# A change to a kernel

A Trainium2 kernel in raw Bass. Each change is traced through the code before it is run; then its result is given, and at the end why.

## The inputs

From the reference program:

~~~python
kernel_name = 'mk_seq_preln_d1_jaxref_r8_c625b3'
~~~

The reference program's inputs, by name, type and shape:

~~~text
L0_attn_x: float32 [4, 1024, 256]
L0_attn_Wqa: float32 [256, 64]
L0_attn_Wqb: float32 [64, 3072]
L0_attn_Wkva: float32 [256, 128]
L0_attn_Wkvb: float32 [64, 4096]
L0_attn_Wout: float32 [2048, 256]
L0_ffn_gate_w: float32 [64, 256]
L0_ffn_mask_up_w: float32 [8, 256, 8]
L0_ffn_gate_proj_w: float32 [8, 176, 256]
L0_ffn_up_proj_w: float32 [8, 176, 256]
L0_ffn_down_proj_w: float32 [8, 256, 176]
L0_ffn_inv_map: int32 [8, 8]
~~~

## The kernel

This version passes the check below. Parts that the changes do not touch are left out, as marked.

~~~python
import numpy as np
import concourse.bass as bass
from concourse import mybir
from contextlib import ExitStack
F32 = mybir.dt.float32
F32R = mybir.dt.float32r
BF16 = mybir.dt.bfloat16
I32 = mybir.dt.int32
ALU = mybir.AluOpType
ACT = mybir.ActivationFunctionType
AX = mybir.AxisListType
B, N, D = 4, 1024, 256
H, NOPE, VD, ROPE = 16, 128, 128, 64
QH = NOPE + ROPE
RANK = 64
P = 128
KC = D // P
NT = N // P
PAIRS = H // 2
SCALE = 1.0 / np.sqrt(QH)
EPS = 1e-5
NEG = -3.0e38
G, GS, I, E, TOPK = 8, 8, 176, 64, 8
# ... lines 24 to 29 stand in the diff
POFF = [[sum(PW[c][:j]) for j in range(4)] for c in range(NC2)]
PBUF = sum(PW[1])
# ... lines 32 to 36 left out
WQ = 2 * P
def mm(nc, out, lhsT, rhs, start, stop):
    return nc.tensor.matmul(out, lhsT, rhs, start=start, stop=stop, skip_group_check=True)
# ... lines 40 to 48 left out
def attention_prepare(nc, t, ins):
    with ExitStack() as ctx:
        def sb(name, shape, dt=F32):
            return ctx.enter_context(nc.sbuf_tensor(name, shape, dt))
        def sem(name):
            return ctx.enter_context(nc.semaphore(name))
# ... lines 55 to 59 left out
        xTh, xTl = sb("xTh", [P, 2, KC, N], F32R), sb("xTl", [P, 2, KC, N], F32R)
        rot1, rot2 = t.rot1, sb("p_rot2", [64, NC2, QC])
        stats, aggr = sb("stats", [P, B, NT, 6]), sb("aggr", [P, 2, NT, 2])
# ... lines 63 to 124 left out
        HEADS = list(range(4, H)) + [0, 1, 2, 3]
# ... lines 126 to 158 left out
        def before(b, n=1):
# ... lines 160 to 271 left out
            def products(x):
                i = x[1]
                w = heads[:, i, :]
                pe.wait_ge(heads_loaded[i // 4], 32)
                mm(nc, ps[:, bank(x), 0:RANK], w[:, 0:P], w[:, P:P + RANK], True, True)
                return mm(nc, ps[:, bank(x), RANK:RANK + D], w[:, P + RANK:], wout[:, HEADS[i], :], True, True)
# ... lines 278 to 403 left out
        def _(pool):
            def scale(x):
                _, b, g = x
                n, at = COUNT[x], (slice(None), b % 2, slice(4 * g, 4 * g + 4))
# ... lines 408 to 425 left out
            job = {"scale_ready": scale, "k_added": key_sum, "k_low": key_low}
            nc.gpsimd.memset(minus_half[:], -0.5)
# ... lines 428 to 437 stand in the diff
    t.hl_sign, t.eid = sb("hl_sign", [P, 2]), sb("eid", [P, 2])
    t.inv_raw = sb("inv_raw", [P, t.words * E], I32)
    t.inv_f, t.inv_n, t.onehot = sb("inv_f", [P, E]), sb("inv_n", [P, E]), sb("onehot", [P, 2, E])
    t.x2 = [sb("x2_0", [P, HT, D])]
    t.stats, t.aggr, t.rstd = sb("f_stats", [P, HT, 6]), sb("f_aggr", [P, HT, 2]), sb("f_rstd", [P, HT])
# ... lines 443 to 449 stand in the diff
    t.xn_first, t.xn_others = t.early_xn.rearrange("p (t d) -> p t d", d=D), t.cosT[:].rearrange("p (t d) -> p t d", d=D)
    t.sst = t.rot1[:].rearrange("p a (m s) -> p (a m) s", s=32)
    t.xTh, t.xTl, t.sT = t.qh, t.ql, t.xq
    t.gu_loaded = [sem(f"experts_{q}_loaded") for q in range(2)]
# ... lines 454 to 457 left out
    t.xn_ready, t.xT_ps, t.xT_h, t.xT_l = sem("f_xn_ready"), sem("f_xT_ps"), sem("f_xT_h"), sem("f_xT_l")
    t.lg_ps, t.lg_sub, t.lg_exp, t.w_sel = sem("logits_ps"), sem("logits_shifted"), sem("logits_exp"), sem("w_selected")
    t.wT_ps, t.wT_sb = sem("wselT_ps"), sem("wselT_sb")
    t.fl_ps, t.fl_sub, t.fl_exp = sem("flat_ps"), sem("flat_shifted"), sem("flat_exp")
    t.soft_rdy, t.sT_ps, t.sT_rdy = sem("soft_ready"), sem("sT_ps"), sem("sT_ready")
# ... lines 463 to 515 stand in the diff
    nc.sync.dma_start(t.x2[0][:], t.x2_dram.rearrange("b (t p) d -> b p t d", p=P)[0][:, 0:HT, :])\
        .then_inc(t.x2_loaded[0], 16)
    nc.sync.dma_start(t.gw_raw[:], ins["gate_w"]).then_inc(t.r_loaded, 16)
    nc.sync.dma_start(t.hl_sign[:], ins["hl_sign"]).then_inc(t.r_loaded, 16)
    nc.sync.dma_start(t.eid[:], ins["eid"]).then_inc(t.r_loaded, 16)
    nc.sync.dma_start(t.inv_raw[:], ins["inv_map"].partition_broadcast(P)).then_inc(t.r_loaded, 16)
def router_weights_high(nc, t):
    nc.scalar.wait_ge(t.r_loaded, 16 * 4)
    nc.scalar.copy(t.gw[:, :, 0, :], t.gw_raw[:]).then_inc(t.gw_h, 1)
# ... lines 525 to 527 left out
def router_tensor(nc, t, H, part, bank):
    pe = nc.tensor
    if part in (0, 1):
# ... lines 531 to 572 left out
def router_scalar(nc, t, H, part, bank):
    act = nc.scalar
    if part in (0, 1):
        act.wait_ge(t.xT_ps, 2 * H + part + 1)
        act.copy(t.xTh[:, part, half_cols(H)], bank).then_inc(t.xT_h, 1)
    elif part == 2:
        act.wait_ge(t.lg_sub, H + 1)
        act.activation(t.sc, t.lg, ACT.Exp).then_inc(t.lg_exp, 1)
    elif part == 3:
        act.wait_ge(t.wT_ps, H + 1)
        act.copy(t.wselT[:].rearrange("p a n -> p (a n)"), bank[:, 0:HT // 2 * P]).then_inc(t.wT_sb, 1)
    elif part == 4:
        act.wait_ge(t.fl_sub, H + 1)
        act.activation(t.sc, t.lg, ACT.Exp).then_inc(t.fl_exp, 1)
    else:
        act.wait_ge(t.sT_ps, 2 * H + part - 4)
        act.copy(t.sT[:, part - 5, half_cols(H)], bank).then_inc(t.sT_rdy, 1)
def router_vector(nc, t, H, part, bank):
    dve = nc.vector
    def step(ins_):
        t.steps += 1
        ins_.then_inc(t.chain, 1)
        dve.wait_ge(t.chain, t.steps)
# ... lines 596 to 608 left out
    elif part in (1, 2):
# ... lines 610 to 618 left out
        step(dve.tensor_reduce(out=t.r1[:], in_=t.lg, axis=AX.X, op=ALU.max))
# ... lines 620 to 622 left out
        step(dve.tensor_reduce(out=t.r1[:], in_=t.sc, axis=AX.X, op=ALU.add))
# ... lines 624 to 628 left out
    elif part == 5:
# ... lines 630 to 633 left out
        dve.tensor_tensor(t.wsel, t.sc, t.rest, ALU.subtract).then_inc(t.w_sel, 1)
    elif part == 6:
# ... lines 636 to 642 stand in the diff
        dve.tensor_tensor(lgf, lgf, t.r8[:].unsqueeze(2).to_broadcast([P, HT * G, GS]), ALU.subtract)\
            .then_inc(t.fl_sub, 1)
# ... lines 645 to 647 left out
        step(dve.tensor_reduce(out=t.r8[:], in_=scf, axis=AX.X, op=ALU.add))
# ... lines 649 to 657 left out
def router_experts(nc, t):
    dve = nc.vector
    def step(ins_):
        t.steps += 1
        ins_.then_inc(t.chain, 1)
        dve.wait_ge(t.chain, t.steps)
# ... lines 664 to 669 left out
def router_root(nc, t, H):
    pool = nc.gpsimd
    pool.wait_ge(t.st2, HT * (H + 1))
    pool.tensor_scalar(t.vareps[:], t.aggr[:, :, 1], EPS, None, ALU.add).then_inc(t.ve, 1)
    pool.wait_ge(t.ve, H + 1)
    pool.tensor_tensor(t.rstd[:], t.vareps[:], t.minus_half[:], ALU.pow).then_inc(t.rs, 1)
def router_norm(nc, t, H, i):
    nc.gpsimd.wait_ge(t.rs, H + 1)
    to = t.xn_others if H else t.xn_first
    nc.gpsimd.tensor_scalar(to[:, i, :], t.x2[H % 3][:, i, :], t.aggr[:, i, 0:1], t.rstd[:, i:i + 1], ALU.subtract,
                            ALU.mult).then_inc(t.xn_ready, 1)
def attention(nc, t, ins):
    with ExitStack() as ctx:
        def sb(name, shape, dt=F32):
            return ctx.enter_context(nc.sbuf_tensor(name, shape, dt))
        def sem(name):
            return ctx.enter_context(nc.semaphore(name))
        qh, ql, rot1, mask = t.qh, t.ql, t.rot1, t.mask
# ... lines 688 to 698 left out
        banks = ctx.enter_context(nc.psum_tensor("aps", [P, 8, 512], F32))
# ... lines 700 to 717 left out
        y_ps, y_added = sem("y_ps"), sem("y_added")
# ... lines 719 to 751 left out
        def O(c):
            return ("o", c)
        def OHIGH(c):
            return ("ohigh", c)
        def OLOW(c):
            return ("olow", c)
        def ACC(c, i):
            return ("acc", c, i)
# ... lines 760 to 798 left out
                      S(1, 0, 0): 2}
        AFTER_EXPERTS = [x for x in VECTOR if x[0] == "max" and x[1] == 1][2]
# ... lines 801 to 816 stand in the diff
            return banks[:, BANK_LAST[R(part)], :]
        def age(x):
# ... lines 819 to 842 left out
        SS = [x for x in TENSOR if x[0] == "s"]
        COUNT, KINDS = {}, {}
# ... lines 845 to 851 stand in the diff
            return COUNT[x, r]
        def of(kind, x):
# ... lines 854 to 904 left out
        def _(sp):
# ... lines 906 to 945 left out
            def after_job(r, n):
# ... lines 947 to 969 left out
                if r == LAST - PAIRS:
                    if n == 1:
                        sp.wait_ge(x2_stored, 64)
                        load_router(nc, t, ins)
                    if n == 4:
# ... lines 975 to 982 stand in the diff
                if r == 0:
                    sp.wait_ge(t.values_stored, 32)
# ... lines 985 to 999 left out
                if r == LAST - 1:
                    queries_of_second_half(LAST - 2)
                    load_experts(nc, t, ins, 0, slice(2, 3))
                    sp.wait_ge(pv_done, last_of("p", 0, LAST - 1))
                    sp.dma_start(t.x2[1][:], x2_v[0][:, HT:2 * HT, :]).then_inc(t.x2_loaded[1], 16)
                    sp.dma_start(t.mu4[:], ins["mask_up_w"]).then_inc(t.mu_loaded, 16)
# ... lines 1006 to 1011 stand in the diff
        @block.tensor
        def _(pe):
            def run(r):
                def banks_free(x):
                    for y, rr in bank_users(x, r):
                        if y[0] == "s":
                            pe.wait_ge(e_done, count(of("exp", y), rr))
                        elif y[0] == "q":
                            pe.wait_ge(q_raw, count(of("raw", y), rr))
# ... lines 1021 to 1078 left out
                def y_job(x):
# ... lines 1080 to 1083 left out
                    for k in range(2):
                        tok = slice((4 * c + 2 * i + k) * P, (4 * c + 2 * i + k + 1) * P)
# ... lines 1086 to 1088 left out
                    last.then_inc(y_ps, 1)
                def router_job(x):
                    part = x[1]
                    if part in (0, 1):
# ... lines 1093 to 1099 stand in the diff
                for x in tensor_body(r):
                    job[x[0]](x)
# ... lines 1102 to 1104 left out
        def _(act):
            def run(r):
# ... lines 1107 to 1121 left out
                def exp_job(x):
                    _, c, a, j = x
                    w, at = PW[c][j], at_of(S(c, a, j), r)
# ... lines 1125 to 1160 left out
        def _(dve):
            def run(r):
# ... lines 1163 to 1229 left out
                job = {"max": max_job, "tr": turn_job, "inv": inv_job, "o": o_job, "acc": acc_job,
# ... lines 1231 to 1242 left out
        def _(pool):
            def run(r):
                def rot_job(x):
                    rotate(nc.gpsimd, x, r)
                def low_job(x):
                    query_low(nc.gpsimd, x, r)
                def olow_job(x):
                    _, c = x
                    cols = slice(c * QC, (c + 1) * QC)
                    pool.wait_ge(o_high, count(OHIGH(c), r))
                    nc.gpsimd.tensor_tensor(ol[:, cols], o32[:, c, :], oh[:, cols].bitcast(F32),
                                            ALU.subtract).then_inc(o_low, 1)
                def stats_job(x):
# ... lines 1256 to 1262 stand in the diff
                        pool.wait_ge(q_ps, max(at_pair(Q(1, a), LAST - PAIRS - 1) for a in range(2)))
                        router_root(nc, t, 0)
                        for i in range(HT):
                            router_norm(nc, t, 0, i)
            nc.gpsimd.memset(mask[:, 0:N - P], 0.0).then_inc(mask_cleared, 1)
            nc.gpsimd.memset(t.minus_half[:], -0.5)
# ... lines 1269 to 1310 stand in the diff
                first = H % 2 * HT
                return v[H // 2][:, first + tiles.start:first + tiles.stop, :]
            def load(H):
                sp.dma_start(x2[H % 3][:], half(x2_v, H)).then_inc(x_loaded[H % 3], 16)
# ... lines 1315 to 1546 stand in the diff
    with ExitStack() as ctx:
        t = Shared()
        t.wq_dram = nc.dram_tensor("wq_scratch", [PAIRS, P, 2, WQ], F32, kind="Internal").ap()
# ... lines 1550 to 1555 stand in the diff
            return ctx.enter_context(nc.sbuf_tensor(name, shape, dt))
        def sem(name):
            return ctx.enter_context(nc.semaphore(name))
        with nc.sbuf_tensor("raw_numbers", [P, 10 * N], F32) as raw:
# ... lines 1560 to 1565 left out
        t.kTh, t.kTl = shared("kTh", [P, 2, N], F32R), shared("kTl", [P, 2, N], F32R)
        t.xq, t.v32 = shared("xq", [P, 2, N], F32R), shared("v32", [P, 2, NT, RANK])
        t.cosT, t.mask, t.rot1 = shared("cosT", [P, N]), shared("mask_row", [P, N]), shared("rot1", [P, 2, QC])
        router_state(t, ins, shared, sem)
        t.values_stored = sem("values_stored")
        with ExitStack() as at:
            def sb(name, shape, dt=F32):
                return at.enter_context(nc.sbuf_tensor(name, shape, dt))
            with nc.sbuf_tensor("raw_third", [P, 2 * WQ], F32) as raw:
# ... lines 1575 to 1596 left out
def kernel(L0_attn_x, L0_attn_Wqa, L0_attn_Wqb, L0_attn_Wkva, L0_attn_Wkvb, L0_attn_Wout, L0_ffn_gate_w,
# ... lines 1598 to 1601 left out
    arrays = {"x": L0_attn_x, "Wqa": L0_attn_Wqa, "Wqb": L0_attn_Wqb, "Wkva": L0_attn_Wkva, "Wkvb": L0_attn_Wkvb,
              "Wout": L0_attn_Wout, "gate_w": L0_ffn_gate_w, "mask_up_w": L0_ffn_mask_up_w,
              "gate_proj_w": L0_ffn_gate_proj_w, "up_proj_w": L0_ffn_up_proj_w, "down_proj_w": L0_ffn_down_proj_w}
    arrays = {k: np.asarray(v) for k, v in arrays.items()}
# ... lines 1606 to 1613 left out
    rope = wqb[:, :, NOPE:].reshape(RANK, PAIRS, 2, ROPE // 2, 2).transpose(0, 1, 2, 4, 3).reshape(RANK, PAIRS, 2, ROPE)
# ... lines 1615 to 1623 stand in the diff
    arrays = {k: np.ascontiguousarray(v) for k, v in arrays.items()}
    arrays["inv_map"] = np.ascontiguousarray(L0_ffn_inv_map).reshape(-1).view(np.int32)
    arrays.update(constants())
    ins, feed = {}, {}
    for k, v in arrays.items():
        ins[k] = nc.dram_tensor(f"in_{k}", v.shape, mybir.dt.from_np(v.dtype), kind="ExternalInput").ap()
# ... lines 1630 to 1634 left out
~~~

## The check

Each version is built for the chip and then run in the instruction-level simulator with its race detector on. The run must end, and the outputs must be finite and agree with the reference within bounds. A version can fail by a data race, a semaphore race, a deadlock, NaN or inf, wrong values, a read of memory that it has not written, or a refusal by the build. The simulator fills memory that was never written with NaN and refuses most reads of bytes that still belong to an earlier tile.

## Change 1, to the kernel above

~~~diff
--- before.py
+++ after.py
@@ -24,6 +24,7 @@
 GI = G * I
 MC = GI // P
 GU = 2 * I
+GB = 2 * P
 QC = 512
 NC2 = N // QC
 PW = [[(4 * c + j + 1) * P for j in range(4)] for c in range(NC2)]
@@ -428,10 +429,18 @@
             for x in POOL:
                 job[x[0]](x).then_inc(DONE[x[0]], 1)
 HT, HN = NT // 2, N // 2
-PIECES = [(0, 1024), (1024, 2048), (2048, 2560), (2560, KC * 4 * GU)]
-FIRST_QUAD, SECOND_QUAD = (0, 2, 1, 3), (1, 0, 2, 3)
+WORDS = [5 * KC * GB, 6 * KC * GB]
+PIECES = [[(a, min(a + (1024 if a < 2048 else 512), w)) for a in (0, 1024, 2048, 2560) if a < w] for w in WORDS]
+FIRST_QUAD, SECOND_QUAD = (0, 2, 1), (1, 0, 2, 3)
+MIXED = {4: [(0, slice(0, 48), P), (1, slice(48, 96), P), (2, slice(96, P), P)],
+         5: [(2, slice(0, 16), 160), (3, slice(16, 64), P), (4, slice(64, 112), P), (5, slice(112, P), P)],
+         10: [(5, slice(0, 32), 144), (6, slice(32, 80), P), (7, slice(80, P), P)]}
+MEMBERS = [MIXED.get(m, [(m if m < 4 else m - 2, slice(0, P), 0)]) for m in range(MC)]
+SOFT = [[(0, m)] for m in range(5)] + [[(0, 5), (1, 5)]] + [[(1, m)] for m in range(5)]
+DIMS = [g * I + first + r for members in MEMBERS for g, rows, first in members for r in range(rows.stop - rows.start)]
+MASK_WORDS = 448
 EARLY_AT = 2 * 2 * WQ + N + 2 * PAIRS * D
-EARLY_WORDS = 4 * KC * 4 * GU + 2 * HT * D + KC * G * 4 * GS + 5 * GU
+EARLY_WORDS = 2 * sum(WORDS) + 2 * HT * D + KC * G * 4 * GS + 3 * MASK_WORDS
 def router_state(t, ins, sb, sem):
     t.words = ins["inv_map"].shape[0] // E
     t.gw_raw, t.gw = sb("gw_raw", [P, KC, E]), sb("gw_high_low", [P, KC, 2, E], F32R)
@@ -443,7 +452,7 @@
     t.vareps, t.minus_half = sb("f_vareps", [P, HT]), sb("minus_half", [P, HT])
     t.r1, t.r8, t.top = sb("r1", [P, HT]), sb("r8", [P, HT * G]), sb("top", [P, HT, 8])
     t.wselT, t.soft_h = sb("wselT", [P, 2, P]), sb("soft_h", [P, HT * G, GS], F32R)
-    t.mass = sb("mass", [P, 2, HT, G])
+    t.mass, t.massT = sb("mass", [P, 2, G * HT]), sb("mass_turned", [P, G * HT])
     t.spot_v, t.spot_s = Spots(sb("f_spot_v", [1, 64])), sb("f_spot_s", [1, 2])
     t.lg, t.sc, t.rest, t.wsel = (t.mask[:, k * HT * E:(k + 1) * HT * E].rearrange("p (t e) -> p t e", e=E)
                                   for k in range(4))
@@ -463,53 +472,81 @@
     t.first_high, t.first_low = sem("first_quad_high"), sem("first_quad_low")
     t.mu_loaded, t.x2_stored = sem("mask_up_loaded"), sem("x2_stored")
     t.mw_ps, t.mw_h, t.mw_signed, t.mw_rdy = sem("mw_ps"), sem("mw_high"), sem("mw_signed"), sem("mw_ready")
+    t.mw_zero, t.mass_turned, t.mass_kept = sem("mw_zero"), sem("mass_turned"), sem("mass_kept")
+    t.mwz = [[t.kTh[:, q, GB * n:GB * n + GB] for n in range(4)] + [t.kTl[:, q, GB * n:GB * n + GB] for n in range(2)]
+             for q in range(2)]
 def early_experts(nc, t):
     with ExitStack() as ctx:
         def sb(name, shape, dt=F32):
             return ctx.enter_context(nc.sbuf_tensor(name, shape, dt))
         t.wth, t.wtl = [], []
         t.x2.append(sb("x2_1", [P, HT, D]))
-        t.mu4, t.mws = sb("mu4", [P, KC, G, 4 * GS]), sb("mws", [P, GU])
+        t.mu4, t.mws = sb("mu4", [P, KC, G, 4 * GS]), sb("mws", [P, MASK_WORDS])
         for q in range(2):
-            t.wth.append(sb(f"wth_{q}", [P, KC * 4 * GU], F32R))
-            t.wtl.append(sb(f"wtl_{q}", [P, KC * 4 * GU], F32R))
+            t.wth.append(sb(f"wth_{q}", [P, WORDS[q]], F32R))
+            t.wtl.append(sb(f"wtl_{q}", [P, WORDS[q]], F32R))
         t.x2.append(sb("x2_2", [P, HT, D]))
-        t.mwh, t.mw = sb("mwh", [P, 2, GU], F32R), sb("mw", [P, 2, GU], F32R)
+        t.mwh = sb("mwh", [P, 2, MASK_WORDS], F32R)
     t.raw[0].append(t.raw_third)
-    for q in range(2):
-        t.raw[q].append(t.v32[:, q].rearrange("p t c -> p (t c)")[:, 0:PIECES[3][1] - PIECES[3][0]])
+    t.raw[1].append(t.v32[:, 1].rearrange("p t c -> p (t c)"))
 def half_cols(H):
     return slice(H % 2 * HN, (H % 2 + 1) * HN)
 def load_experts(nc, t, ins, q, pieces):
-    for (a, b), raw in list(zip(PIECES, t.raw[q]))[pieces]:
-        nc.sync.dma_start(raw, ins["gate_up"][q, :, a:b]).then_inc(t.gu_loaded[q], 16)
-def columns(w, g, k):
-    first = (k * 4 + g % 4) * GU
-    return w[g // 4][:, first:first + GU]
+    for (a, b), raw in list(zip(PIECES[q], t.raw[q]))[pieces]:
+        nc.sync.dma_start(raw, ins["gate_up"][:, q * WORDS[0] + a:q * WORDS[0] + b]).then_inc(t.gu_loaded[q], 16)
+def columns(w, m, k, u):
+    first = ((m % 5 if m < 10 else 5) * KC + k) * GB + u * P
+    return w[m // 5 if m < 10 else 1][:, first:first + P]
+def both_columns(w, m, k, rows):
+    q = 0 if m < 5 else 1
+    first = ((m - 5 * q) * KC + k) * GB
+    return w[q][:, first:first + GB].rearrange("p (u c) -> p u c", u=2)[:, :, rows]
+def mask_places(q):
+    blocks = [(m, 0, P) for m in range(6 * q, 6 * q + 4)] + [(10 if q else 4, 2 * P, 48)] + ([(5, 352, 48)] if q else [])
+    return [(g, m, rows, first, width) for m, first, width in blocks for g, rows, _ in MEMBERS[m]]
+def mask_part(v, g, rows, first, width):
+    row = slice(32 * (g % 4), 32 * (g % 4) + 32)
+    return v[row, first:first + 2 * width].rearrange("p (u c) -> p u c", u=2)[:, :, 0:rows.stop - rows.start]
 def mask_products(nc, t, q, bank):
     nc.tensor.wait_ge(t.mu_loaded, 16)
     for n, (k, part) in enumerate([(k, part) for k in range(KC) for part in (t.wth, t.wtl)]):
-        for gg in range(4):
-            g = 4 * q + gg
-            last = mm(nc, bank[32 * gg:32 * gg + 32, 0:GU], t.mu4[:, k, g, :], columns(part, g, k).bitcast(F32),
-                      n == 0, n == 3)
+        for g, m, rows, first, width in mask_places(q):
+            last = mm(nc, mask_part(bank, g, rows, first, width), t.mu4[:, k, g, :],
+                      both_columns(part, m, k, rows).bitcast(F32), n == 0, n == 3)
     last.then_inc(t.mw_ps, 1)
+def mask_clear(nc, t, q):
+    nc.gpsimd.memset(t.kTh[:, q, :].bitcast(F32), 0.0)
+    nc.gpsimd.memset(t.kTl[:, q, 0:2 * GB].bitcast(F32), 0.0).then_inc(t.mw_zero, 1)
 def mask_high(nc, t, q, bank):
     nc.scalar.wait_ge(t.mw_ps, q + 1)
-    nc.scalar.copy(t.mwh[:, q, :], bank[:, 0:GU]).then_inc(t.mw_h, 1)
+    for g, m, rows, first, width in mask_places(q):
+        last = nc.scalar.copy(mask_part(t.mwh[:, q, :], g, rows, first, width), mask_part(bank, g, rows, first, width))
+    last.then_inc(t.mw_h, 1)
 def mask_low(nc, t, q, bank):
     nc.vector.wait_ge(t.mw_h, q + 1)
     nc.vector.tensor_scalar(t.mws[:], t.mwh[:, q, :].bitcast(F32), t.hl_sign[:, 0:1], None, ALU.mult)\
         .then_inc(t.mw_signed, 1)
     nc.vector.wait_ge(t.mw_signed, q + 1)
-    nc.vector.scalar_tensor_tensor(out=t.mw[:, q, :], in0=bank[:, 0:GU], scalar=t.hl_sign[:, 1:2], in1=t.mws[:],
-                                   op0=ALU.mult, op1=ALU.add).then_inc(t.mw_rdy, 1)
+    nc.vector.wait_ge(t.mw_zero, q + 1)
+    for g, m, rows, first, width in mask_places(q):
+        row = slice(32 * (g % 4), 32 * (g % 4) + 32)
+        entry = g % 4 if width == P else 5 if m == 5 else 4
+        to = t.mwz[g // 4][entry][row, :].rearrange("p (u c) -> p u c", u=2)[:, :, rows]
+        last = nc.vector.scalar_tensor_tensor(out=to, in0=mask_part(bank, g, rows, first, width),
+                                              scalar=t.hl_sign[row, 1:2], in1=mask_part(t.mws[:], g, rows, first, width),
+                                              op0=ALU.mult, op1=ALU.add)
+    last.then_inc(t.mw_rdy, 1)
+def keep_mass(nc, t, H):
+    nc.sync.wait_ge(t.mass_turned, H + 1)
+    to = t.mass_dram[H % 2].rearrange("g (t a i) -> a (g t) i", a=4, i=32)
+    for a in range(4):
+        nc.sync.dma_start(to[a], t.massT[32 * a:32 * a + 32, :]).then_inc(t.mass_kept, 16)
 def first_quad_high(nc, t, n):
-    (a, b), raw = PIECES[n], t.raw[0][n]
-    nc.scalar.wait_ge(t.gu_loaded[0], 16 * len(PIECES))
+    (a, b), raw = PIECES[0][n], t.raw[0][n]
+    nc.scalar.wait_ge(t.gu_loaded[0], 16 * len(PIECES[0]))
     nc.scalar.copy(t.wth[0][:, a:b], raw).then_inc(t.first_high, 1)
 def first_quad_low(nc, t, n):
-    (a, b), raw = PIECES[n], t.raw[0][n]
+    (a, b), raw = PIECES[0][n], t.raw[0][n]
     nc.vector.wait_ge(t.first_high, FIRST_QUAD.index(n) + 1)
     nc.vector.tensor_tensor(t.wtl[0][:, a:b], raw, t.wth[0][:, a:b].bitcast(F32), ALU.subtract).then_inc(t.first_low, 1)
 def load_router(nc, t, ins):
@@ -636,7 +673,11 @@
         fl = bank[:, 0:HT * E].rearrange("p (m s) -> p m s", s=GS)
         lgf = t.lg.rearrange("p t (g s) -> p (t g) s", s=GS)
         dve.wait_ge(t.fl_ps, H + 1)
-        dve.tensor_reduce(out=t.mass[:, H % 2].rearrange("p t g -> p (t g)"), in_=fl, axis=AX.X, op=ALU.add)
+        step(dve.tensor_reduce(out=t.mass[:, H % 2].rearrange("p (g t) -> p t g", t=HT),
+                               in_=fl.rearrange("p (t g) s -> p t g s", g=G), axis=AX.X, op=ALU.add))
+        if H > 0:
+            dve.wait_ge(t.mass_kept, 64 * H)
+        dve.transpose(t.massT[:], t.mass[:, H % 2]).then_inc(t.mass_turned, 1)
         step(dve.tensor_scalar(lgf, fl, 0.0, -1.0e9, ALU.is_equal, ALU.mult))
         step(dve.tensor_tensor(lgf, fl, lgf, ALU.add))
         step(dve.tensor_reduce(out=t.r8[:], in_=lgf, axis=AX.X, op=ALU.max))
@@ -801,16 +842,16 @@
         def R(part):
             return ("router", part)
         LAST = B * PAIRS
-        MASK, STATS = ("mask",), ("stats",)
+        MASK, STATS, ZERO = ("mask",), ("stats",), ("zero",)
         def QUAD(n):
             return ("quad", n)
         TENSOR_LAST = [R(0), R(1), PV(1, 0), R(2), Y(0, 0), Y(0, 1)] + [PV(1, n) for n in range(1, PARTS[1])] + \
             [R(3), R(4), MASK, Y(1, 0), Y(1, 1)]
         VECTOR_LAST = [INV(1), R(1), R(2), STATS, ACC(0, 0), ACC(0, 1), R(3), R(4), R(5), QUAD(0), QUAD(2), QUAD(1),
-                       QUAD(3), O(1), R(6), MASK, ACC(1, 0), ACC(1, 1)]
-        SCALAR_LAST = [R(0), R(1), QUAD(0), QUAD(2), QUAD(1), QUAD(3), R(2), R(3), OHIGH(1), MASK, R(4)]
+                       O(1), R(6), MASK, ACC(1, 0), ACC(1, 1)]
+        SCALAR_LAST = [R(0), R(1), QUAD(0), QUAD(2), QUAD(1), R(2), R(3), OHIGH(1), MASK, R(4)]
         FIRST_ROPE = [ROT(0, 0), ROT(0, 1), LOW(0, 0), LOW(0, 1)]
-        POOL_LAST = [STATS, OLOW(1)]
+        POOL_LAST = [STATS, OLOW(1), ZERO]
         SYNC_LAST = [KEEP(1), SPREAD(1)]
         BANK_LAST = {R(0): 2, R(1): 3, R(2): 2, R(3): 3, R(4): 3, MASK: 5, Y(0, 0): 0, Y(0, 1): 1, Y(1, 0): 0, Y(1, 1): 1}
         def router_bank(part):
@@ -845,7 +886,7 @@
         for bodies in (tensor_body, vector_body, scalar_body, pool_body, sync_body):
             for r in BODIES:
                 for x in bodies(r):
-                    if x[0] not in ("router", "mask", "stats", "quad"):
+                    if x[0] not in ("router", "mask", "stats", "quad", "zero"):
                         KINDS[x[0]] = KINDS.get(x[0], 0) + 1
                         COUNT[x, r] = KINDS[x[0]]
         def count(x, r):
@@ -975,8 +1016,6 @@
                         load_experts(nc, t, ins, 0, slice(0, 1))
                 if r == LAST - PAIRS + 1 and n == 3:
                     load_experts(nc, t, ins, 0, slice(1, 2))
-                if r == LAST - PAIRS + 2 and n == 3:
-                    load_experts(nc, t, ins, 0, slice(3, 4))
             job = {"spw": keep_inverses, "spr": spread_inverses, "sw": swap}
             sp.dma_start(mask[:, N - P:N], ins["mask"]).then_inc(mask_loaded, 16)
             for r in BODIES:
@@ -1006,6 +1045,7 @@
             scores_of(LAST - 1)
             queries_of_second_half(LAST - 1)
             load_experts(nc, t, ins, 1, slice(0, 4))
+            keep_mass(nc, t, 0)
             all_added(LAST - 1)
             for n in range(4):
                 store_acc(B - 1, n)
@@ -1093,7 +1133,7 @@
                         banks_free(x)
                     router_tensor(nc, t, 0, part, router_bank(part))
                 def mask_job(x):
-                    pe.wait_ge(t.first_low, len(PIECES))
+                    pe.wait_ge(t.first_low, len(PIECES[0]))
                     pe.wait_ge(o_sb, count(O(1), r))
                     mask_products(nc, t, 0, banks[:, BANK_LAST[MASK], :])
                 job = {"q": q_job, "s": s_job, "p": pv_job, "y": y_job, "router": router_job, "mask": mask_job}
@@ -1256,7 +1296,10 @@
                     router_root(nc, t, 1)
                     for i in range(HT):
                         router_norm(nc, t, 1, i)
-                job = {"rot": rot_job, "low": low_job, "olow": olow_job, "stats": stats_job}
+                def zero_job(x):
+                    pool.wait_ge(t.first_low, len(PIECES[0]))
+                    mask_clear(nc, t, 0)
+                job = {"rot": rot_job, "low": low_job, "olow": olow_job, "stats": stats_job, "zero": zero_job}
                 for x in pool_body(r):
                     job[x[0]](x)
                     if r == LAST - 1 and x == [y for y in pool_body(r) if y[0:2] == ("low", 1)][-1]:
@@ -1269,42 +1312,43 @@
             for r in BODIES:
                 run(r)
 def ffn(nc, t, ins, out):
-    TILES, HALVES = B * NT, 2 * B
-    GB = 5
+    HALVES = 2 * B
+    TOTAL, LAG, SLOTS = HALVES * MC, 2, 3
     with ExitStack() as ctx:
         def sb(name, shape, dt=F32):
             return ctx.enter_context(nc.sbuf_tensor(name, shape, dt))
         def sem(name):
             return ctx.enter_context(nc.semaphore(name))
-        raw_d, act_sb = sb("raw_down", [P, MC, D]), sb("act_sb", [P, 2, GI])
-        sb("filler", [P, EARLY_AT - 2 * GI - MC * D])
+        raw_d = sb("raw_down", [P, MC, D])
+        sg, act_sb = sb("sg", [P, SLOTS, HN]), sb("act_sb", [P, SLOTS, HN])
+        sb("filler", [P, EARLY_AT - 2 * SLOTS * HN - MC * D])
         sb("early", [P, EARLY_WORDS])
         dh, dl = sb("dh", [P, MC, D], F32R), sb("dl", [P, MC, D], F32R)
-        wth, wtl, x2 = t.wth, t.wtl, t.x2
-        sg = sb("sg", [P, GB, I])
-        aTh, aTl = sb("aTh", [P, 2, MC, P], F32R), sb("aTl", [P, 2, MC, P], F32R)
+        aTh, aTl = sb("aTh", [P, SLOTS, HN], F32R), sb("aTl", [P, SLOTS, HN], F32R)
+        mass_b = sb("mass_b", [P, MC, HN])
+        x2 = t.x2
         banks = ctx.enter_context(nc.psum_tensor("fps", [P, 8, 512], F32))
-        at_bank, y_bank, r_bank = banks[:, 5, :], banks[:, 6, 0:D], banks[:, 7, :]
+        r_bank = banks[:, 7, :]
+        def y_of(i):
+            return banks[:, 4 + i // 2, i % 2 * D:(i % 2 + 1) * D]
         down_loaded = sem("down_loaded")
         gu_h, gu_lv, gu_lp = sem("gate_up_high"), sem("gate_up_low_by_vector"), sem("gate_up_low_by_pool")
         d_h, d_l = sem("down_high"), sem("down_low")
-        mw, mw_rdy = t.mw, t.mw_rdy
         x_loaded, x_stored = t.x2_loaded, [sem(f"f_x_stored_{k}") for k in range(3)]
-        gu_ps, silu_done, a_ready = sem("gate_up_ps"), sem("silu_done"), sem("a_ready")
-        aT_ps, aT_h, aT_l, y_ps, o_ready = sem("aT_ps"), sem("aT_high"), sem("aT_low"), sem("y_ps"), sem("out_ready")
+        mass_loaded = [sem(f"mass_{m}_loaded") for m in range(MC)]
+        gate_ps, up_ps, silu_done, weighted, act_done = (sem("gate_ps"), sem("up_ps"), sem("silu_done"), sem("silu_weighted"),
+                                                         sem("act_done"))
+        aT_h, aT_l, d_done, o_ready = sem("aT_high"), sem("aT_low"), sem("down_done"), sem("out_ready")
         block = ctx.enter_context(nc.Block())
         x2_v = t.x2_dram.rearrange("b (t p) d -> b p t d", p=P)
         out_v = out.rearrange("b (t p) d -> b p t d", p=P)
-        def turned_in(i, q):
-            return banks[:, (i * G + q - 1) % GB, :] if i == TILES - 1 and q > 0 else at_bank
-        def blocks(q):
+        def thirds(q):
             return range(4 * q, min(4 * q + 4, MC))
-        PE_AT = {0: (-4, "after 4"), 1: (-4, "after 6"), 2: (-3, "after 1"), 3: (-2, "after 3"), 4: (-2, "after 4"),
-                 5: (0, "after 1"), 6: (0, "after 3")}
-        ACT_AT = {0: (-4, "after silus"), 1: (-4, "before high"), 2: (-3, "after silus"), 3: (-2, "before silus"),
-                  4: (-1, "after silus"), 5: (0, "first"), 6: (0, "before silus")}
-        DVE_AT = {0: (-5, "after sum"), 1: (-4, "after sum"), 2: (-4, "after sum"), 3: (-3, "before gates"),
-                  4: (-3, "after sum"), 5: (-2, "first"), 6: (-2, "after sum"), 7: (-1, "after sum")}
+        def tok(H):
+            return slice(H % 2 * HN, (H % 2 + 1) * HN)
+        PE_AT = {0: 2, 1: 3, 2: 4, 3: 6, 4: 7, 5: 9, 6: 10}
+        ACT_AT = {0: 2, 1: 3, 2: 5, 3: 6, 4: 8, 5: 9, 6: 10}
+        DVE_AT = {0: 0, 1: 2, 2: 3, 3: 4, 4: 5, 5: 5, 6: 7, 7: 8}
         @block.sync
         def _(sp):
             def half(v, H, tiles=slice(0, HT)):
@@ -1315,232 +1359,224 @@
             def store(H, tiles=slice(0, HT)):
                 sp.wait_ge(o_ready, HT * H + tiles.stop)
                 sp.dma_start(half(out_v, H, tiles), x2[H % 3][:, tiles, :]).then_inc(x_stored[H % 3], 16)
+            def spread_mass(H, m):
+                if H > 0:
+                    sp.wait_ge(weighted, (H - 1) * MC + m + 1)
+                for g, rows, _ in MEMBERS[m]:
+                    row = t.mass_dram[H % 2, g]
+                    sp.dma_start(mass_b[rows, m, :], row.partition_broadcast(rows.stop - rows.start))\
+                        .then_inc(mass_loaded[m], 16)
+            sp.wait_ge(t.mass_kept, 64)
+            for m in range(4):
+                spread_mass(0, m)
             load(2)
             sp.wait_ge(t.x2_stored, 64 * B)
             sp.dma_start(raw_d[:], ins["down"].rearrange("(m p) d -> p m d", p=P)).then_inc(down_loaded, 16)
+            for m in range(4, MC):
+                spread_mass(0, m)
             for H in range(HALVES - 1):
-                store(H)
-                if H + 3 < HALVES:
-                    sp.wait_ge(x_stored[H % 3], 16 * (H // 3 + 1))
-                    load(H + 3)
+                if H > 0:
+                    store(H - 1)
+                    if H + 2 < HALVES:
+                        sp.wait_ge(x_stored[(H - 1) % 3], 16 * ((H - 1) // 3 + 1))
+                        load(H + 2)
+                keep_mass(nc, t, H + 1)
+                sp.wait_ge(t.mass_kept, 64 * (H + 2))
+                for m in range(MC):
+                    spread_mass(H + 1, m)
             last = HALVES - 1
+            store(last - 1)
             for tiles in (slice(0, 2), slice(2, 3), slice(3, 4)):
                 store(last, tiles)
             for s in range(3):
                 sp.wait_ge(x_stored[s], 16 * (len(range(s, HALVES, 3)) + (2 if last % 3 == s else 0)))
         @block.tensor
         def _(pe):
-            def tok_of(i):
-                return slice(i % NT * P, (i % NT + 1) * P)
-            def gate_up(i, g):
-                n = i * G + g
-                if i % HT == 0 and g == 0:
-                    pe.wait_ge(t.xT_l, 2 * (i // HT) + 2)
-                if n >= GB:
-                    pe.wait_ge(a_ready, n - GB + 1)
+            def products(n, u):
+                H, m = divmod(n, MC)
+                if m == 0:
+                    pe.wait_ge(t.xT_l, 2 * H + 2)
+                if n >= 2:
+                    pe.wait_ge((silu_done, act_done)[u], n - 1)
                 for k in range(KC):
-                    for j, (x, w) in enumerate(((t.xTh, wth), (t.xTh, wtl), (t.xTl, wth))):
-                        mm(nc, banks[:, n % GB, 0:GU], x[:, k, tok_of(i)], columns(w, g, k), k == 0 and j == 0, False)
-            def soft(i, q):
-                if i % HT == 0:
-                    pe.wait_ge(t.sT_rdy, 2 * (i // HT) + q + 1)
-                if i == 0:
-                    pe.wait_ge(mw_rdy, q + 1)
-                for gg in range(4):
-                    g = 4 * q + gg
-                    rows = slice(32 * gg, 32 * gg + 32)
-                    last = mm(nc, banks[:, (i * G + g) % GB, 0:GU], t.sT[rows, q, tok_of(i)], mw[rows, q, :], False, True)
-                last.then_inc(gu_ps, 1)
-            def transposes(i, q):
-                if q < 2:
-                    pe.wait_ge(a_ready, i * G + (3, 6)[q])
-                if q == 2 and i == TILES - 1:
-                    pe.wait_ge(a_ready, i * G + G)
-                elif q == 2:
-                    pe.wait_ge(aT_l, 3 * i + 2)
-                elif i + q == 0:
-                    pe.wait_ge(mw_rdy, 1)
-                for m in blocks(q):
-                    last = nc.tensor.transpose(turned_in(i, q)[:, (m - 4 * q) * P:(m - 4 * q + 1) * P],
-                                               act_sb[:, i % 2, m * P:(m + 1) * P], t.ident[:])
-                last.then_inc(aT_ps, 1)
-            def down(i, q):
-                if i == 0:
-                    pe.wait_ge(d_l, q + 1)
-                pe.wait_ge(aT_l, 3 * i + q + 1)
-                for m in blocks(q):
+                    for j, (x, w) in enumerate(((t.xTh, t.wth), (t.xTh, t.wtl), (t.xTl, t.wth))):
+                        mm(nc, banks[:, 2 * (n % 2) + u, :], columns(w, m, k, u), x[:, k, tok(H)], k == 0 and j == 0, False)
+            def soft(n, u):
+                H, m = divmod(n, MC)
+                entries = SOFT[m]
+                if u == 0 and m in (0, 5):
+                    pe.wait_ge(t.sT_rdy, 2 * H + (1 if m == 0 else 2))
+                if u == 0 and H == 0 and m in (0, 5):
+                    pe.wait_ge(t.mw_rdy, 1 if m == 0 else 2)
+                for q, e in entries:
+                    last = mm(nc, banks[:, 2 * (n % 2) + u, :], t.mwz[q][e][:, u * P:(u + 1) * P], t.sT[:, q, tok(H)],
+                              False, (q, e) == entries[-1])
+                last.then_inc((gate_ps, up_ps)[u], 1)
+            def down(n):
+                H, m = divmod(n, MC)
+                if H == 0 and m % 4 == 0:
+                    pe.wait_ge(d_l, m // 4 + 1)
+                if m == 0 and H > 0:
+                    pe.wait_ge(o_ready, HT * H)
+                pe.wait_ge(aT_l, n + 1)
+                for i in range(HT):
                     for j, (a, w) in enumerate(((aTh, dh), (aTh, dl), (aTl, dh))):
-                        last = mm(nc, y_bank, a[:, i % 2, m, :], w[:, m, :], m == 0 and j == 0, m == MC - 1 and j == 2)
-                if q == 2:
-                    last.then_inc(y_ps, 1)
-            def parts(i, position):
-                for part, (offset, place) in PE_AT.items():
-                    H = (i - offset) // HT
-                    if (i - offset) % HT == 0 and 0 <= H < HALVES and place == position and (H > 0 or offset == 0):
-                        router_tensor(nc, t, H, part, r_bank)
-            for i in range(TILES):
-                gate_up(i, 0)
-                if i > 0:
-                    down(i - 1, 0)
-                gate_up(i, 1)
-                if i > 0:
-                    parts(i, "after 1")
-                    transposes(i - 1, 1)
-                gate_up(i, 2)
-                gate_up(i, 3)
-                if i == 0:
-                    parts(i, "after 1")
-                parts(i, "after 3")
-                if i > 0:
-                    transposes(i - 1, 2)
-                if i > 0:
-                    down(i - 1, 1)
-                soft(i, 0)
-                if i == 0:
-                    pe.wait_ge(gu_lv, 2)
-                    pe.wait_ge(gu_lp, 2)
-                    mask_products(nc, t, 1, banks[:, 6, :])
-                gate_up(i, 4)
-                parts(i, "after 4")
-                if i > 0:
-                    down(i - 1, 2)
-                gate_up(i, 5)
-                gate_up(i, 6)
-                parts(i, "after 6")
-                gate_up(i, 7)
-                transposes(i, 0)
-                soft(i, 1)
-            last = TILES - 1
-            down(last, 0)
-            transposes(last, 1)
-            transposes(last, 2)
-            down(last, 1)
-            down(last, 2)
+                        last = mm(nc, y_of(i), a[:, n % SLOTS, i * P:(i + 1) * P], w[:, m, :], m == 0 and j == 0,
+                                  m == MC - 1 and j == 2)
+                last.then_inc(d_done, 1)
+            def parts(n):
+                H, m = divmod(n, MC)
+                for part, at in PE_AT.items():
+                    if at == m and H + 1 < HALVES:
+                        router_tensor(nc, t, H + 1, part, r_bank)
+            for n in range(TOTAL + LAG):
+                if n == 1:
+                    continue
+                if n == 0:
+                    for k in (0, 1):
+                        products(0, k)
+                    products(1, 0)
+                    router_tensor(nc, t, 0, 5, r_bank)
+                    products(1, 1)
+                    for k in (0, 1):
+                        for u in range(2):
+                            soft(k, u)
+                        if k == 0:
+                            router_tensor(nc, t, 0, 6, r_bank)
+                elif n < TOTAL:
+                    for u in range(2):
+                        products(n, u)
+                        soft(n, u)
+                    parts(n)
+                    if n == 3:
+                        pe.wait_ge(gu_lv, 2)
+                        pe.wait_ge(gu_lp, 2)
+                        mask_products(nc, t, 1, banks[:, 6, :])
+                if n >= LAG:
+                    down(n - LAG)
         @block.scalar
         def _(act):
             def second_quad_high():
-                act.wait_ge(t.gu_loaded[1], 16 * len(PIECES))
+                act.wait_ge(t.gu_loaded[1], 16 * len(PIECES[1]))
                 for n in SECOND_QUAD:
-                    (a, b), raw = PIECES[n], t.raw[1][n]
-                    nc.scalar.copy(wth[1][:, a:b], raw).then_inc(gu_h, 1)
+                    (a, b), raw = PIECES[1][n], t.raw[1][n]
+                    nc.scalar.copy(t.wth[1][:, a:b], raw).then_inc(gu_h, 1)
             def down_high(q):
                 act.wait_ge(down_loaded, 16)
-                m = blocks(q)
+                m = thirds(q)
                 nc.scalar.copy(dh[:, m.start:m.stop, :], raw_d[:, m.start:m.stop, :]).then_inc(d_h, 1)
-            def silus(i, q):
-                act.wait_ge(gu_ps, 2 * i + q + 1)
-                for g in range(4 * q, 4 * q + 4):
-                    n = i * G + g
-                    nc.scalar.activation(sg[:, n % GB, :], banks[:, n % GB, 0:I], ACT.Silu).then_inc(silu_done, 1)
-            def high(i, q):
-                act.wait_ge(aT_ps, 3 * i + q + 1)
-                if i >= 2 and q == 0:
-                    act.wait_ge(y_ps, i - 1)
-                m = blocks(q)
-                nc.scalar.copy(aTh[:, i % 2, m.start:m.stop, :].rearrange("p m n -> p (m n)"),
-                               turned_in(i, q)[:, 0:len(m) * P]).then_inc(aT_h, 1)
-            def parts(i, position):
-                for part, (offset, place) in ACT_AT.items():
-                    H = (i - offset) // HT
-                    if (i - offset) % HT == 0 and 0 <= H < HALVES and place == position and (H > 0 or offset == 0):
-                        router_scalar(nc, t, H, part, r_bank)
+            def silu(n):
+                act.wait_ge(gate_ps, n + 1)
+                if n >= SLOTS:
+                    act.wait_ge(act_done, n - SLOTS + 1)
+                nc.scalar.activation(sg[:, n % SLOTS, :], banks[:, 2 * (n % 2), :], ACT.Silu).then_inc(silu_done, 1)
+            def high(n):
+                act.wait_ge(act_done, n + 1)
+                if n >= SLOTS:
+                    act.wait_ge(d_done, n - SLOTS + 1)
+                nc.scalar.copy(aTh[:, n % SLOTS, :], act_sb[:, n % SLOTS, :]).then_inc(aT_h, 1)
+            def parts(n):
+                H, m = divmod(n, MC)
+                for part, at in ACT_AT.items():
+                    if at == m and H + 1 < HALVES:
+                        router_scalar(nc, t, H + 1, part, r_bank)
             second_quad_high()
-            for i in range(TILES):
-                parts(i, "first")
-                if i > 0:
-                    high(i - 1, 1)
-                    high(i - 1, 2)
-                parts(i, "before silus")
-                silus(i, 0)
-                if i == 0:
+            router_scalar(nc, t, 0, 5, r_bank)
+            router_scalar(nc, t, 0, 6, r_bank)
+            for n in range(TOTAL):
+                silu(n)
+                if n == 0:
+                    down_high(0)
+                if n == 1:
+                    down_high(1)
+                    down_high(2)
+                if n > 0:
+                    high(n - 1)
+                if n == 3:
                     mask_high(nc, t, 1, banks[:, 6, :])
-                    down_high(0)
-                parts(i, "after silus")
-                if i == 0:
-                    down_high(1)
-                parts(i, "before high")
-                if i == 0:
-                    down_high(2)
-                high(i, 0)
-                silus(i, 1)
-            high(TILES - 1, 1)
-            high(TILES - 1, 2)
+                parts(n)
+            high(TOTAL - 1)
         @block.vector
         def _(dve):
             def second_quad_low():
                 for n in (0, 2):
-                    (a, b), raw = PIECES[n], t.raw[1][n]
+                    (a, b), raw = PIECES[1][n], t.raw[1][n]
                     dve.wait_ge(gu_h, SECOND_QUAD.index(n) + 1)
-                    nc.vector.tensor_tensor(wtl[1][:, a:b], raw, wth[1][:, a:b].bitcast(F32), ALU.subtract)\
+                    nc.vector.tensor_tensor(t.wtl[1][:, a:b], raw, t.wth[1][:, a:b].bitcast(F32), ALU.subtract)\
                         .then_inc(gu_lv, 1)
             def down_low(q):
                 dve.wait_ge(d_h, q + 1)
-                m = blocks(q)
+                m = thirds(q)
                 nc.vector.tensor_tensor(dl[:, m.start:m.stop, :], raw_d[:, m.start:m.stop, :],
                                         dh[:, m.start:m.stop, :].bitcast(F32), ALU.subtract).then_inc(d_l, 1)
-            def gates(i, q):
-                for g in range(4 * q, 4 * q + 4):
-                    n = i * G + g
-                    dve.wait_ge(silu_done, n + 1)
-                    nc.vector.scalar_tensor_tensor(out=act_sb[:, i % 2, g * I:(g + 1) * I], in0=banks[:, n % GB, I:GU],
-                                                   scalar=t.mass[:, i // HT % 2, i % HT, g:g + 1], in1=sg[:, n % GB, :],
-                                                   op0=ALU.mult, op1=ALU.mult).then_inc(a_ready, 1)
-            def low(i, q):
-                dve.wait_ge(aT_h, 3 * i + q + 1)
-                m = blocks(q)
-                nc.vector.tensor_tensor(aTl[:, i % 2, m.start:m.stop, :].rearrange("p m n -> p (m n)"),
-                                        turned_in(i, q)[:, 0:len(m) * P],
-                                        aTh[:, i % 2, m.start:m.stop, :].rearrange("p m n -> p (m n)").bitcast(F32),
-                                        ALU.subtract).then_inc(aT_l, 1)
-            def add_up(i):
-                dve.wait_ge(y_ps, i + 1)
-                tile = x2[i // HT % 3][:, i % HT, :]
-                nc.vector.tensor_tensor(tile, y_bank, tile, ALU.add).then_inc(o_ready, 1)
-            def parts(i, position):
-                for part, (offset, place) in DVE_AT.items():
-                    H = (i - offset) // HT
-                    if (i - offset) % HT == 0 and 0 < H < HALVES and place == position:
-                        router_vector(nc, t, H, part, r_bank)
+            def gate(n):
+                dve.wait_ge(up_ps, n + 1)
+                dve.wait_ge(weighted, n + 1)
+                if n >= SLOTS:
+                    dve.wait_ge(aT_h, n - SLOTS + 1)
+                nc.vector.tensor_tensor(act_sb[:, n % SLOTS, :], banks[:, 2 * (n % 2) + 1, :], sg[:, n % SLOTS, :],
+                                        ALU.mult).then_inc(act_done, 1)
+            def low(n):
+                dve.wait_ge(aT_h, n + 1)
+                if n >= SLOTS:
+                    dve.wait_ge(d_done, n - SLOTS + 1)
+                nc.vector.tensor_tensor(aTl[:, n % SLOTS, :], act_sb[:, n % SLOTS, :],
+                                        aTh[:, n % SLOTS, :].bitcast(F32), ALU.subtract).then_inc(aT_l, 1)
+            def add_up(H):
+                dve.wait_ge(d_done, (H + 1) * MC)
+                for i in range(HT):
+                    tile = x2[H % 3][:, i, :]
+                    nc.vector.tensor_tensor(tile, y_of(i), tile, ALU.add).then_inc(o_ready, 1)
+            def parts(n):
+                H, m = divmod(n, MC)
+                for part, at in DVE_AT.items():
+                    if at == m and H + 1 < HALVES and (H > 0 or part > 0):
+                        router_vector(nc, t, H + 1, part, r_bank)
             router_vector(nc, t, 0, 7, None)
             second_quad_low()
-            for i in range(TILES):
-                parts(i, "first")
-                if i > 0:
-                    low(i - 1, 1)
-                    low(i - 1, 2)
-                parts(i, "before gates")
-                gates(i, 0)
-                if i > 0:
-                    add_up(i - 1)
-                if i == 0:
+            for n in range(TOTAL):
+                gate(n)
+                if n == 0:
+                    down_low(0)
+                if n > 0:
+                    low(n - 1)
+                if n == 1:
+                    down_low(1)
+                    down_low(2)
+                if n == 4:
                     mask_low(nc, t, 1, banks[:, 6, :])
-                    down_low(0)
-                parts(i, "after sum")
-                if i == 0:
-                    down_low(1)
-                low(i, 0)
-                gates(i, 1)
-                if i == 0:
-                    down_low(2)
-            last = TILES - 1
-            low(last, 1)
-            low(last, 2)
-            add_up(last)
+                parts(n)
+                if n % MC == LAG - 1 and n > MC:
+                    add_up(n // MC - 1)
+            low(TOTAL - 1)
+            add_up(HALVES - 1)
         @block.gpsimd
         def _(pool):
             def second_quad_low():
                 for n in (1, 3):
-                    (a, b), raw = PIECES[n], t.raw[1][n]
+                    (a, b), raw = PIECES[1][n], t.raw[1][n]
                     pool.wait_ge(gu_h, SECOND_QUAD.index(n) + 1)
-                    nc.gpsimd.tensor_tensor(wtl[1][:, a:b], raw, wth[1][:, a:b].bitcast(F32), ALU.subtract)\
+                    nc.gpsimd.tensor_tensor(t.wtl[1][:, a:b], raw, t.wth[1][:, a:b].bitcast(F32), ALU.subtract)\
                         .then_inc(gu_lp, 1)
+            def weigh(n):
+                H, m = divmod(n, MC)
+                pool.wait_ge(silu_done, n + 1)
+                pool.wait_ge(mass_loaded[m], 16 * len(MEMBERS[m]) * (H + 1))
+                nc.gpsimd.tensor_tensor(sg[:, n % SLOTS, :], sg[:, n % SLOTS, :], mass_b[:, m, :], ALU.mult)\
+                    .then_inc(weighted, 1)
             pool.wait_ge(t.soft_rdy, 2)
             second_quad_low()
-            for H in range(2, HALVES):
-                router_root(nc, t, H)
-                pool.wait_ge(t.xT_ps, 2 * H)
-                for i in range(HT):
-                    router_norm(nc, t, H, i)
+            pool.wait_ge(gu_lv, 2)
+            mask_clear(nc, t, 1)
+            for n in range(TOTAL):
+                H, m = divmod(n, MC)
+                weigh(n)
+                if m in (0, 1) and 0 < H < HALVES - 1:
+                    if m == 0:
+                        router_root(nc, t, H + 1)
+                        pool.wait_ge(t.xT_ps, 2 * H + 2)
+                    for i in range(2 * m, 2 * m + 2):
+                        router_norm(nc, t, H + 1, i)
 class Shared:
     pass
 def build(nc, ins, out):
@@ -1550,6 +1586,7 @@
         t.kq_dram = nc.dram_tensor("keys_scratch", [2, P, 3, N], F32, kind="Internal").ap()
         t.v_dram = nc.dram_tensor("values_scratch", [B, N, RANK], F32, kind="Internal").ap()
         t.l_dram = nc.dram_tensor("inverses_scratch", [2, 8, P], F32, kind="Internal").ap()
+        t.mass_dram = nc.dram_tensor("mass_scratch", [2, G, HN], F32, kind="Internal").ap()
         t.x2_dram = nc.dram_tensor("x2_scratch", [B, N, D], F32, kind="Internal").ap()
         t.ident = ctx.enter_context(nc.sbuf_tensor("ident", [P, P], F32))
         def shared(name, shape, dt=F32):
@@ -1615,9 +1652,9 @@
     arrays["Wqb_rope"] = np.concatenate([rope, rope], 0)
     arrays = {k: np.asarray(v) for k, v in arrays.items()}
     gate, up = arrays.pop("gate_proj_w"), arrays.pop("up_proj_w")
-    arrays["gate_up"] = np.stack([gate, up], 1).reshape(2, 4, 2, I, KC, P).transpose(0, 5, 4, 1, 2, 3)\
-        .reshape(2, P, KC * 4 * GU)
-    arrays["down"] = arrays.pop("down_proj_w").transpose(0, 2, 1).reshape(GI, D)
+    arrays["gate_up"] = np.stack([v.reshape(GI, D)[DIMS].reshape(MC, P, KC, P) for v in (gate, up)], 1)\
+        .transpose(4, 0, 3, 1, 2).reshape(P, sum(WORDS))
+    arrays["down"] = arrays.pop("down_proj_w").transpose(0, 2, 1).reshape(GI, D)[DIMS]
     arrays["gate_w"] = arrays["gate_w"].T.reshape(KC, P, E).transpose(1, 0, 2)
     arrays["mask_up_w"] = np.tile(arrays["mask_up_w"].transpose(1, 0, 2).reshape(KC, P, G, GS).transpose(1, 0, 2, 3),
                                   (1, 1, 1, 4))
~~~

### Trace

1. Hunks in order.
 - Constants: `GB = 256`, `WORDS = [2560, 3072]`, `PIECES` per quad, `MIXED`, `MEMBERS`, `SOFT`, `DIMS`, `EARLY_WORDS`.
 - `router_state`: `t.mass` becomes [P, 2, 32], plus `t.massT` [P, 32].
 - `early_experts`: other sizes for `wth/wtl`, `mws`, `mwh`; `t.mw` gone; `t.mwz` views over `kTh/kTl` (made in `router_state`); raw piece 3 only for quad 1.
 - Mask helpers: block-wise products, copies and subtracts on 32-row strips; `mask_clear`; `keep_mass`.
 - `router_vector` part 6: stepped reduce, transpose, wait on `mass_kept`.
 - Attention lists: QUAD(3) removed, ZERO added on Pool, `keep_mass(0)` on sync.
 - `ffn`: rewritten with hidden dims on partitions, 8 halves of 11 blocks, banks 0-3 gate/up, 4-5 down, 6 mask, 7 router.
 - `build` and `kernel`: `mass_dram`, new weight layout.

2. Sizes. GI = 1408, MC = 11. PIECES[0] = (0,1024), (1024,2048), (2048,2560); the fourth start is not below 2560. PIECES[1] adds (2560,3072), 512 words; `t.v32[:, 1]` is 8·64 = 512 words, so it fits. FIRST_QUAD has three entries and QUAD(3) and `slice(3,4)` for quad 0 are gone, so `first_low` reaches 3 = `len(PIECES[0])`. `load_experts(..., 0, slice(2,3))` remains. The counts agree.

3. Does DIMS cover each expert's 176 rows once? Group 0: m=0 gives 0..127, m=4 rows 0..47 gives 128..175. Groups 1, 2: m=4 gives 128..175 and, for 2, 32 rows 128..159; m=5 adds 160..175. Group 3: m=3, then m=5 48 rows. Group 4: m=6 and m=5 rows 64..111. Group 5: m=7, m=5 16 rows 128..143, m=10 32 rows 144..175. Groups 6, 7: m=8, 9, then 48 each in m=10. All covered.

4. `columns`: m<5 reads quad 0 at (m·2+k)·256; m=5..9 reads quad 1 at entry m%5 = 0..4; m=10 entry 5. This matches DRAM order (P, MC, KC, 2, P)? The source is stacked to (MC, 2, P, KC, P): stack on axis 1 of (MC, P, KC, P) gives axes m, u, c, kc, p; transpose(4,0,3,1,2) gives p, m, kc, u, c. That is the layout read. `q * WORDS[0]` offset is right.

5. `mask_places(0)`: m=0..3 width 128 at first 0, m=4 at 256 with width 48. Yields for m=4 groups 0, 1, 2 with rows 48, 48, 32 wide. Strip 32·(g%4), columns 256..352, within 448. Group 3 in quad 0 has only m=3, but its tail lies in m=5, handled in `mask_places(1)`? Quad 1: m=6..9, m=10 at 256, m=5 at 352 with width 48. MEMBERS[5] is groups 2, 3, 4, 5, all of them included in q=1. Groups 2 and 3 then use strips 64 and 96 at 352..448; groups 4, 5 strips 0 and 32. Groups 6, 7 at strips 64, 96 columns 256..352 from m=10; group 5 strip 32 columns 256..320. No overlap, since m=5 has its own columns. 352+96 = 448 fits.

6. `mask_products` start flags: within one quadrant, several groups open in one bank, each with `n == 0` as start. The order is n outer, places inner. On n=0 all places start; each clears the bits of the whole bank in that quadrant. After the last start in strip 0 (quad 0: m=4, g=0), the bits for columns 0..255 are clear, while columns 256..351 are set. At n=1 without start, the m=0 product finds its bits clear and overwrites its n=0 partial sum rather than adding. The Trainium skill's PSUM page states exactly this: a second `first_mm` in the bank and quadrant clears the first group's bits. So the k=0 high product is lost for the blocks 0..2 of quad 0, leaving three of four terms. Is the order in strip 0 really m=0 before m=4? `blocks` lists 0..3 then 4; yes. The removed code had one group per strip, 32·gg, so it had no such clash.

7. Can anything close this? `mm` passes `start=start` straight with `skip_group_check=True`, which suppresses a check and does not alter flags. Is `start` on `nc.tensor.matmul` `first_mm`? The skill calls the flag `first_mm` and the code's use of start as the first of a group matches. The simulator follows written bits. The mask weights with k=0 high part missing: about half the contraction over D (k=0 covers 128 of 256 dims), a large error in the mask weights for m=0,1,2 (and 6..10, where later blocks share strips). Strip 3 of quad 0 has only m=3, so it is intact.

8. Does it matter to the output? The mask weights go through `mwz` to `soft`, adding to the gate and up columns in banks 0-3. The magnitude cannot be formed exactly, but the correction is part of the model's hidden values, and the high/low splitting throughout suggests tight bounds. The error is finite.

9. Is unwritten data met earlier? `mask_high` copies only the written strips, but `mask_low` multiplies all of `t.mwh[:, q, :]`: `t.mws[:]` from 448 columns × 128 partitions. For q=0, columns 352..447 and strip 3 columns 256.. were never written under the name `mwh`. Does a full read hit unwritten bytes? `mwh` is allocated in `early_experts`, in a stretch that overlays attention-time or preparation buffers, whose lines are largely left out.

10. Chasing step 9: quad 0's `mwh` columns 352..447 in all strips, plus strip 96 columns 256..351 and strip 64 columns 320..351, are read by `nc.vector.tensor_scalar(t.mws[:], t.mwh[:, q, :].bitcast(F32), ...)`. No printed line writes them: `router_state` and `mask_clear` touch other buffers, `mask_clear` only `kTh`/`kTl`. Quad 1 similarly leaves strips 0 and others unwritten: strip 0 columns 256..351 have no member. So the read is of bytes never written under `mwh`. It occurs in MASK of the vector's last body, before any output. The consumers of `mws` use `mask_part` only, so the bad values go nowhere, yet the read itself is what the check refuses.

11. Remaining places, briefly. `dve.transpose` of [128, 32] is four 32×32 blocks, so `massT[32a + g·4+t, i]` holds token i of strip a; `keep_mass` writes `(g t) i` at a, agreeing. In `mask_low`, `to` is in `kTh` or `kTl`, which `mask_clear` clears after `first_low` reaches 3; the printed wait does not name the attention's last readers of `kTh` and `kTl`, and the clear follows OLOW(1), whose `o_high` wait implies the last scores are done, as the output comes after them. `soft(n,u)` uses `d_done`-style waits: products(n) waits `silu_done` n-1 for bank reuse, correct for two bank pairs. Down groups share a bank for i=0,1: `m == 0 and j == 0` starts i=0, runs its three, then i=1 starts and clears bits; at m=1 i=0 overwrites its m=0 sum. This is the same fault as step 6, in banks 4 and 5, with quadrants all shared: for i=0 and 2 the whole first block of hidden dims is lost from the output.

12. Weighing. Correction to step 9-10: the bytes may have been written earlier by another tensor of the same stretch, whose lines are left out, and the surplus `mws` columns are never consumed, so that read is a possible fault and not a certain one. The flag faults rest on printed lines alone and hold on every schedule: `mask_products` with `n == 0` for several blocks per strip, and `down` with `m == 0 and j == 0` for two 256-column halves in one bank. In `down`, i=1's start at m=0 clears i=0's bits before i=0's m=1 product, so tiles 0 and 2 of every half lose their first 128 hidden dims. Nothing is NaN, no order is broken by it, and the values stay finite. The forecast is wrong values, with the stale `mwh` read as the second candidate.

Verdict before the run: it gives wrong values (chance of passing: 20 in 100).

### Result

The version read memory that it had not written, or went out of bounds.

~~~text
RuntimeError: Attempt to read data for sbuf tensor mwh (id: 53) accessed memory that's potentially conflicting with
  - pT_second (line 725, 
~~~

## Trying a fix

Step 10 has it: `mask_low` reads all 448 columns of `mwh`, but `mask_high` fills only strips; the gaps still hold `pT_second` bytes (message cut after line 725). Zeroing the bank permits a whole copy, and cures the start flags of steps 6 and 11.

~~~diff
--- before.py
+++ after.py
@@ -508,10 +508,15 @@
     row = slice(32 * (g % 4), 32 * (g % 4) + 32)
     return v[row, first:first + 2 * width].rearrange("p (u c) -> p u c", u=2)[:, :, 0:rows.stop - rows.start]
+def clear_bank(nc, t, bank):
+    for a, b in ((0, 64), (64, 0)):
+        for c in range(0, 512, 64):
+            mm(nc, bank[a:a + 64, c:c + 64], t.ident[:, a:a + 64], t.ident[:, b:b + 64], True, True)
 def mask_products(nc, t, q, bank):
     nc.tensor.wait_ge(t.mu_loaded, 16)
+    clear_bank(nc, t, bank)
     for n, (k, part) in enumerate([(k, part) for k in range(KC) for part in (t.wth, t.wtl)]):
         for g, m, rows, first, width in mask_places(q):
             last = mm(nc, mask_part(bank, g, rows, first, width), t.mu4[:, k, g, :],
-                      both_columns(part, m, k, rows).bitcast(F32), n == 0, n == 3)
+                      both_columns(part, m, k, rows).bitcast(F32), False, n == 3)
     last.then_inc(t.mw_ps, 1)
 def mask_clear(nc, t, q):
@@ -520,7 +525,5 @@
 def mask_high(nc, t, q, bank):
     nc.scalar.wait_ge(t.mw_ps, q + 1)
-    for g, m, rows, first, width in mask_places(q):
-        last = nc.scalar.copy(mask_part(t.mwh[:, q, :], g, rows, first, width), mask_part(bank, g, rows, first, width))
-    last.then_inc(t.mw_h, 1)
+    nc.scalar.copy(t.mwh[:, q, :], bank[:, 0:MASK_WORDS]).then_inc(t.mw_h, 1)
 def mask_low(nc, t, q, bank):
     nc.vector.wait_ge(t.mw_h, q + 1)
@@ -1419,8 +1422,11 @@
                 if m == 0 and H > 0:
                     pe.wait_ge(o_ready, HT * H)
+                if m == 0:
+                    clear_bank(nc, t, banks[:, 4, :])
+                    clear_bank(nc, t, banks[:, 5, :])
                 pe.wait_ge(aT_l, n + 1)
                 for i in range(HT):
                     for j, (a, w) in enumerate(((aTh, dh), (aTh, dl), (aTl, dh))):
-                        last = mm(nc, y_of(i), a[:, n % SLOTS, i * P:(i + 1) * P], w[:, m, :], m == 0 and j == 0,
+                        last = mm(nc, y_of(i), a[:, n % SLOTS, i * P:(i + 1) * P], w[:, m, :], False,
                                   m == MC - 1 and j == 2)
                 last.then_inc(d_done, 1)
~~~

Disjoint column halves of `ident` multiply to exact zeros, so each shared bank starts at zero and later products without a start are right whether their bit is set or clear. The whole copy then fills every word of `mwh`. The clears follow the waits that free the banks. The risks are a hidden reader of bank 5 and any later fault in the rewritten `ffn`, which the first message hid; hence a moderate chance. Chance of passing: 62 in 100.

The patched version failed with a data race.

~~~text
RaceCondition: Single-core race (core 0)
WRITE(kTl) without proper synchronization with prior op READ(raw_numbers) which is Pool instruction #639, but this WRITE is only synchronized with Pool instructions through #638.
Prior Instruction I-31893 :  PL TensorTensor wait:S[gate_up_high]>=1 out=[dt.float32r@wtl_1_set+1024:[[3072, 128], [1, 1024]]] in=[dt.float32@raw_numbers_set+7168:[[10240, 128], [1, 1024]], dt.float32@wth_1_set+1024:[[3072, 128], [1, 1024]]] op=AluOpType.subtract  update:S[gate_up_low_by_pool]++1
Current Instruction I-31898 :  PL Memset out=[dt.float32@kTl_set+1024:[[2048, 128], [1, 512]]] mode=Const constant=0  update:S[mw_zero]++1
~~~

### A second try, on top of the first

The run shows the `mwh` read gone, and a fault that it hid now shows. `kTl` from word 1024 shares bytes with a raw piece: `second_quad_low` on Pool reads `raw_numbers` from 7168 as piece 1 of `raw[1]`, after `gate_up_high` reaches 1, and adds to `gate_up_low_by_pool`. Then Pool waits only for `gu_lv` at 2, which counts the Vector pieces 0 and 2, and `mask_clear(nc, t, 1)` sets the same bytes to zero. Nothing has waited for the Pool subtraction itself, and Pool's own program order is no completion. Change 1 brought in the clear together with the incomplete wait. The repair waits for both Pool pieces, so `gu_lp` at 2, before the first memset. The clear in attention writes index 0 and its race check has passed.

~~~diff
--- before.py
+++ after.py
@@ -1574,4 +1574,5 @@
             second_quad_low()
             pool.wait_ge(gu_lv, 2)
+            pool.wait_ge(gu_lp, 2)
             mask_clear(nc, t, 1)
             for n in range(TOTAL):
~~~

Pool adds to `gu_lp` once each for pieces 1 and 3, so 2 is reached and means both reads are done; no deadlock can come, as both subtractions stand earlier in the same queue. `gu_lv` covers the other two pieces. Reuse of `act_sb` and `aTl` in later blocks appears ordered through `up_ps` and `d_done`. What remains is a later race or wrong values in the rewritten `ffn`, which has run only in part. Chance of passing: 66 in 100.

The patched version passed the check.

The run confirms both patches together under the check; the version was not run on a chip. They cure the `mwh` read and the Pool race. Given up are the strip copies of `mask_high`, and zeroing matmuls are added; no run tested the start-flag edits alone. The first forecast's "The clears follow the waits that free the banks" fails in the first half: `if m == 0 and H > 0` skips that wait. Those banks have no earlier use in `ffn`; their order after the uses in attention rests on lines that are not printed.

## Why change 1 failed

The check refuses most reads of bytes that an earlier tile still owns, this one included, whether or not anything consumes them.

On a chip this read would do no harm: in the failing version every consumer of `mws` goes through `mask_part`, so the stale columns reach no result. The old `mask_high` copied the whole `bank[:, 0:GU]`, which covered the whole read.

The second fault's rule, as the race detector applies it: a Pool instruction's write over bytes that an earlier instruction reads, even one on the same Pool queue, has to be ordered after that reader's completion, by a wait on its count or on a count that is itself ordered after it, or, on the same engine, by an explicit drain. The count of the Vector pieces was not so ordered. By the GPSIMD page of the Trainium skill, each Q7 core finishes its share of one instruction before it starts the next; both instructions here cover the same 128 partitions, so this pair may well be harmless on a chip, and no run shows harm from it.

The trace in hindsight. Steps 9 and 10 reached the first cause; step 12 undid it. It said the bytes "may have been written earlier by another tensor" and so ranked the read as merely possible. Under the stated check, that case is refused as well: for this read, bytes that are never written and bytes of an earlier tile both fail. The run stops there, before any output can be compared.

Step 10 also misplaced one gap: strip 64 lacks columns 288 to 303 and 336 to 351, not 320 to 351, because `mask_part` splits the field as u by c. Step 5 made the same slip for group 5 of m = 10: its 32 rows take columns 256 to 287 and 304 to 335 of strip 32, not 256 to 320.

The flag faults of steps 6 and 11 follow from the PSUM page of the Trainium skill, though their effect was not run. The patched version has neither: it zeroes the bank first and gives no later product in it a start.

No step compared `mask_clear(nc, t, 1)` with the Pool subtractions before it in `ffn`, which is where the second run stopped. Step 11 looked only at the clear in attention. It also gave `soft` waits it does not have: it waits on `sT_rdy` and `mw_rdy`, while the waits for bank reuse stand in `products`, on `silu_done` for gate and `act_done` for up.

To carry over. When a change replaces a whole-tile write with strip writes, list the strips for each trip and compare them with every later read of that tile. Most whole-tile reads over the gaps are refused whether the bytes are unwritten or an earlier tile's, even if nothing consumes them. When a change clears reused bytes, list every engine that still reads them, the clearing engine included, and find the wait or explicit drain that orders the clear after each, directly or through a later count.
